# A change to a kernel

A Trainium2 kernel in Tile for eight cores. Each change is traced through the code before it is run; then its result is given, and at the end why.

## The inputs

From the reference program:

~~~python
kernel_name = 'mk_seq_preln_d1_jaxref_r4_521079'
_drawn_inputs = setup_float32
def setup_float32(seed: int=0):
    np.random.seed(seed)
    _w = jnp.asarray
    def _L0_attn_setup():
        import jax, jax.numpy as jnp
        import numpy as np
        import math
        HIDDEN = 256
        HEADS = 16
        HEAD_DIM = HIDDEN // HEADS
        MAX_POS = 512
        BATCH = 2
        SEQ = 512
        key = jax.random.key(0)
        ks = jax.random.split(key, 8)
        s = 0.02
        return {'hidden_states': jax.random.normal(ks[0], (BATCH, SEQ, HIDDEN), jnp.float32), 'Wq': jax.random.normal(ks[1], (HIDDEN, HIDDEN), jnp.float32) * s, 'bq': jnp.zeros((HIDDEN,), jnp.float32), 'Wk': jax.random.normal(ks[2], (HIDDEN, HIDDEN), jnp.float32) * s, 'bk': jnp.zeros((HIDDEN,), jnp.float32), 'Wv': jax.random.normal(ks[3], (HIDDEN, HIDDEN), jnp.float32) * s, 'bv': jnp.zeros((HIDDEN,), jnp.float32), 'dist_emb': jax.random.normal(ks[4], (2 * MAX_POS - 1, HEAD_DIM), jnp.float32) * s}
    _L0_attn_in = _L0_attn_setup()
    def _L0_ffn_setup():
        import jax, jax.numpy as jnp
        import numpy as np
        TOP_K = 2
        key = jax.random.key(0)
        ks = jax.random.split(key, 7)
        B, L, D, H, E, S = (2, 512, 256, 128, 16, 512)
        s = lambda fan_in: (1.0 / np.sqrt(fan_in)).astype(np.float32)
        return {'x': jax.random.normal(ks[0], (B, L, D), jnp.float32), 'gate_w': jax.random.normal(ks[1], (E, D), jnp.float32) * s(D), 'w1': jax.random.normal(ks[2], (E, H, D), jnp.float32) * s(D), 'w2': jax.random.normal(ks[3], (E, D, H), jnp.float32) * s(H), 'sfc1': jax.random.normal(ks[4], (S, D), jnp.float32) * s(D), 'sfc2': jax.random.normal(ks[5], (S, D), jnp.float32) * s(D), 'sfc3': jax.random.normal(ks[6], (D, S), jnp.float32) * s(S)}
    _L0_ffn_in = _L0_ffn_setup()
    _d = {'L0_attn_hidden_states': _L0_attn_in['hidden_states'], 'L0_attn_Wq': _L0_attn_in['Wq'], 'L0_attn_bq': _L0_attn_in['bq'], 'L0_attn_Wk': _L0_attn_in['Wk'], 'L0_attn_bk': _L0_attn_in['bk'], 'L0_attn_Wv': _L0_attn_in['Wv'], 'L0_attn_bv': _L0_attn_in['bv'], 'L0_attn_dist_emb': _L0_attn_in['dist_emb'], 'L0_ffn_gate_w': _L0_ffn_in['gate_w'], 'L0_ffn_w1': _L0_ffn_in['w1'], 'L0_ffn_w2': _L0_ffn_in['w2'], 'L0_ffn_sfc1': _L0_ffn_in['sfc1'], 'L0_ffn_sfc2': _L0_ffn_in['sfc2'], 'L0_ffn_sfc3': _L0_ffn_in['sfc3']}
    _x0 = _d['L0_attn_hidden_states']
    _d['L0_attn_hidden_states'] = jax.random.normal(jax.random.fold_in(jax.random.key(0), 1), (8, 1024, 256), dtype=_x0.dtype)
    del _x0
    return _d
def setup_float32(seed=0):
    import zlib
    import numpy as np
    out = dict(_drawn_inputs(seed))
    spreads = {'L0_attn_bq': (0.0, 0.8), 'L0_attn_bk': (0.0, 0.8), 'L0_attn_bv': (0.0, 0.1)}
    factors = {'L0_attn_Wq': 3.877, 'L0_attn_Wk': 3.768, 'L0_attn_dist_emb': 8.0}
    for name, (base, spread) in spreads.items():
        noise = np.random.default_rng([zlib.crc32(name.encode()), seed]).standard_normal(out[name].shape)
        drawn = base * np.exp(spread * noise) if base else spread * noise
        out[name] = jnp.asarray(drawn.astype(out[name].dtype))
    for name, factor in factors.items():
        out[name] = (out[name] * factor).astype(out[name].dtype)
    return out
def setup_inputs():
    return {k: jnp.asarray(v).astype(jnp.bfloat16) for k, v in setup_float32(0).items()}
~~~

## The kernel

This version passes the check below.

~~~python
import concourse.bass as bass
from concourse import mybir
BF = mybir.dt.bfloat16
F32 = mybir.dt.float32
F16 = mybir.dt.float16
A = mybir.AluOpType
AF = mybir.ActivationFunctionType
EPS = 1e-5
def input_shard_spec():
    return {"L0_attn_hidden_states": (("core_a", "core_b", "hbm"), None, None)}
def affine_band(nc, t, n, width, pattern_step):
    nc.gpsimd.memset(t, 1.0)
    nc.gpsimd.affine_select(out=t, in_=t, compare_op=A.is_ge, fill=0.0, base=0,
                            pattern=[[-width, n]], channel_multiplier=1)
    nc.gpsimd.affine_select(out=t, in_=t, compare_op=A.is_ge, fill=0.0, base=width - 1,
                            pattern=[[width, n]], channel_multiplier=-1)
def layernorm(nc, pool, dst, src, n):
    st = pool.tile([128, n, 6], F32, name="ln_st")
    mv = pool.tile([128, n, 2], F32, name="ln_mv")
    rs = pool.tile([128, n], F32, name="ln_rs")
    for i in range(n):
        nc.vector.bn_stats(st[:, i, :], src[:, i, :])
        nc.vector.bn_aggr(mv[:, i, :], st[:, i, :])
    ve = pool.tile([128, 2, n], F32, name="ln_ve")
    nc.gpsimd.memset(ve[:, 1, :], -0.5)
    nc.vector.tensor_scalar(ve[:, 0, :], mv[:, :, 1], EPS, None, op0=A.add)
    nc.gpsimd.tensor_tensor(rs[:], ve[:, 0, :], ve[:, 1, :], op=A.pow)
    for i in range(n):
        nc.vector.tensor_scalar(dst[:, i, :], src[:, i, :], mv[:, i, 0:1], rs[:, i:i + 1],
                                op0=A.subtract, op1=A.mult)
KE_MAX = 60.0
SUM_MIN = 1e-3
SUM_MAX = 1e26
def guarded_attention(tc, ident, mask, T1, T2, KM1, QTr, QT, KT, V, x_d, x2):
    nc = tc.nc
    def mm(o, l, r, start=True, stop=True):
        nc.tensor.matmul(o, l, r, start=start, stop=stop, skip_group_check=True)
    with tc.sbuf_pool(name="ga", bufs=1) as wp, tc.psum_pool(name="gps", bufs=1) as ps:
        with tc.For_i(0, 8) as i:
            qr = wp.tile([128, 16, 16], BF, name="qr")
            nc.vector.tensor_copy(qr[:], QTr[:, bass.ds(i * 16, 16), :])
            qt = wp.tile([128, 2, 128], BF, name="qt")
            nc.vector.tensor_copy(qt[:], QT[:, :, bass.ds(i * 128, 128)])
            t2 = wp.tile([128, 1144], BF, name="t2")
            nc.vector.tensor_copy(t2[:], T2[:, bass.ds(i * 128, 1144)])
            t1 = wp.tile([128, 1144], BF, name="t1")
            nc.vector.tensor_copy(t1[:], T1[:, bass.ds(896 - i * 128, 1144)])
            a = wp.tile([128, 16, 8, 16], BF, name="ga_q1")
            b = wp.tile([128, 2, 8, 128], BF, name="ga_q2")
            for j in range(8):
                nc.vector.tensor_scalar(a[:, :, j, :], qr[:], mask[:, j:j + 1], None, op0=A.mult)
                nc.vector.tensor_scalar(b[:, :, j, :], qt[:], mask[:, j:j + 1], None, op0=A.mult)
            sc = wp.tile([128, 8, 16, 128], F32, name="sc")
            for kb in range(8):
                for g in range(4):
                    kt = ps.tile([128, 4, 128], F32, name="gkt", bufs=2)
                    for w in range(4):
                        p = 16 * kb + 4 * g + w
                        mm(kt[:, w, :], KM1[:, p, :, :].rearrange("r j h -> r (j h)"),
                           t2[:, 1016 - 8 * p:1016 - 8 * p + 128])
                    sg = wp.tile([128, 4, 128], F32, name="gsg", bufs=2)
                    nc.vector.tensor_copy(sg[:], kt[:])
                    for w in range(4):
                        pl = 4 * g + w
                        nc.sync.dma_start(out=sc[8 * pl:8 * pl + 8, kb, :, :].rearrange("k h q -> k (h q)"), in_=sg[:, w, :])
                for g in range(4):
                    st = ps.tile([128, 512], F32, name="gst", bufs=2)
                    bank = st[:].rearrange("k (h p j) -> k h p j", h=16, j=8)
                    for w in range(4):
                        pl = 4 * g + w
                        x0 = 120 - 8 * pl + 128 * kb
                        mm(bank[:, :, w, :], t1[:, x0:x0 + 128], a[:, pl, :, :].rearrange("r j h -> r h j"),
                           start=(w == 0), stop=False)
                    for c in range(2):
                        mm(st[:, c * 256:(c + 1) * 256], KT[:, c, kb * 128:(kb + 1) * 128],
                           b[:, c, :, 32 * g:32 * g + 32], start=False, stop=(c == 1))
                    s_v = sc[:, kb, :, 32 * g:32 * g + 32]
                    nc.vector.tensor_tensor(s_v, st[:].rearrange("k (h q) -> k h q", h=16), s_v, op=A.add)
            mx = wp.tile([128, 2048], F32, name="mx")
            nc.vector.tensor_tensor(mx[:], sc[:, 0, :, :].rearrange("k h q -> k (h q)"),
                                    sc[:, 1, :, :].rearrange("k h q -> k (h q)"), op=A.max)
            for kb in range(2, 8):
                nc.vector.tensor_tensor(mx[:], mx[:], sc[:, kb, :, :].rearrange("k h q -> k (h q)"), op=A.max)
            ma = wp.tile([128, 2048], BF, name="ma")
            nc.gpsimd.partition_all_reduce(ma[:], mx[:], 128, bass.bass_isa.ReduceOp.max)
            acc = ps.tile([128, 512], F32, name="gacc")
            for kb in range(8):
                s_v = sc[:, kb, :, :].rearrange("k h q -> k (h q)")
                nc.vector.tensor_tensor(s_v, s_v, ma[:], op=A.subtract)
                pr = wp.tile([128, 16, 128], BF, name="gp")
                nc.scalar.activation(pr[:].rearrange("k h q -> k (h q)"), s_v, AF.Exp)
                for h in range(16):
                    mm(acc[:, h * 17:(h + 1) * 17], pr[:, h, :], V[:, kb, h, :], start=(kb == 0 and h == 0), stop=(kb == 7))
            av = acc[:, 0:272].rearrange("q (h e) -> q h e", e=17)
            rc = wp.tile([128, 16], F32, name="grc")
            nc.vector.reciprocal(rc[:], av[:, :, 16])
            cx = wp.tile([128, 16, 16], F32, name="gcx")
            nc.vector.tensor_tensor(cx[:], av[:, :, 0:16], rc[:].unsqueeze(2).broadcast_to([128, 16, 16]), op=A.mult)
            xb = wp.tile([128, 1, 256], BF, name="gxb")
            nc.sync.dma_start(out=xb[:], in_=x_d.rearrange("(b p) c -> p b c", p=128)[:, bass.ds(i, 1), :])
            nc.vector.tensor_tensor(x2[:, bass.ds(i, 1), :].rearrange("p o c -> p (o c)"), cx[:].rearrange("q h d -> q (h d)"),
                                    xb[:].rearrange("p o c -> p (o c)"), op=A.add)
def kernel(tc, ins, outs):
    nc = tc.nc
    x_d = ins["L0_attn_hidden_states"][0]
    out_d = outs[0]
    def mm(o, l, r, start=True, stop=True):
        nc.tensor.matmul(o, l, r, start=start, stop=stop, skip_group_check=True)
    with tc.sbuf_pool(name="const", bufs=1) as cp, tc.tile_pool(name="dr", bufs=1, space=bass.MemoryType.DRAM) as dpool:
        ident = cp.tile([128, 128], BF, name="ident")
        anti = cp.tile([128, 128], BF, name="anti")
        mask = cp.tile([128, 8], F32, name="mask")
        ones = cp.tile([1, 128], BF, name="ones")
        onef = cp.tile([128, 1], F32, name="onef")
        iota = cp.tile([128, 16], F32, name="iota")
        x2 = cp.tile([128, 8, 256], F32, name="x2")
        xT = cp.tile([128, 2, 1024], BF, name="xT")
        w1T = cp.tile([128, 2, 2048], BF, name="w1T")
        w2T = cp.tile([128, 1, 4096], BF, name="w2T")
        s1T = cp.tile([128, 2, 512], BF, name="s1T")
        s2T = cp.tile([128, 2, 512], BF, name="s2T")
        s3T = cp.tile([128, 4, 256], BF, name="s3T")
        gwT = cp.tile([128, 2, 16], BF, name="gwT")
        gd = dpool.tile([16, 1024], BF, name="gd")
        class Prep:
            def __init__(self, pool, blk):
                self.pool, self.blk = pool, blk
            def t(self, shape, dt, name):
                return self.pool.tile(shape, dt, name="pr_" + name, tag="pr_" + name, bufs=2)
            def norm_a(self):
                st = self.t([128, 6], F32, "st")
                nc.vector.bn_stats(st[:], x2[:, self.blk, :])
                self.mv = self.t([128, 2], F32, "mv")
                nc.vector.bn_aggr(self.mv[:], st[:])
            def norm_b(self):
                ve = self.t([128, 2], F32, "ve")
                nc.gpsimd.memset(ve[:, 1:2], -0.5)
                nc.vector.tensor_scalar(ve[:, 0:1], self.mv[:, 1:2], EPS, None, op0=A.add)
                self.rs = self.t([128, 1], F32, "rs")
                nc.gpsimd.tensor_tensor(self.rs[:], ve[:, 0:1], ve[:, 1:2], op=A.pow)
            def norm(self):
                self.norm_a()
                self.norm_b()
            def norm2(self):
                blk, mv, rs = self.blk, self.mv, self.rs
                xn = self.t([128, 256], BF, "xn")
                nc.vector.tensor_scalar(xn[:], x2[:, blk, :], mv[:, 0:1], rs[:], op0=A.subtract, op1=A.mult)
                self.xn = xn
            def turn(self):
                blk = self.blk
                nc.sync.dma_start_transpose(out=xT[:, :, blk * 128:(blk + 1) * 128], in_=self.xn[:])
            def logits(self, dst, fresh):
                blk = self.blk
                self.lg = dst
                for c in range(2):
                    mm(dst, xT[:, c, blk * 128:(blk + 1) * 128], gwT[:, c, :], start=(fresh and c == 0), stop=(c == 1))
            def gate_steps(self):
                blk = self.blk
                lg = self.t([128, 16], F32, "lg")
                m8 = self.t([128, 8], F32, "m8")
                ix = self.t([128, 8], mybir.dt.uint32, "ix")
                xf = self.t([128, 2], F32, "xf")
                w = self.t([128, 4], F32, "w")
                g2 = self.t([128, 2, 16], F32, "g2")
                ds = self.t([128, 32], BF, "ds")
                dt = self.t([32, 128], BF, "dt")
                def a():
                    nc.gpsimd.memset(ds[:, 16:32], 0.0)
                    nc.vector.tensor_copy(lg[:], self.lg)
                    nc.vector.max(m8[:], lg[:])
                def b():
                    nc.vector.max_index(ix[:], m8[:], lg[:])
                    nc.vector.tensor_copy(xf[:], ix[:, 0:2])
                    nc.vector.tensor_tensor(w[:, 2:3], m8[:, 0:1], m8[:, 1:2], op=A.subtract)
                def c():
                    nc.scalar.activation(w[:, 3:4], w[:, 2:3], AF.Tanh, scale=0.5)
                def d():
                    nc.vector.tensor_scalar(w[:, 0:1], w[:, 3:4], 0.5, 0.5, op0=A.mult, op1=A.add)
                    nc.vector.tensor_scalar(w[:, 1:2], w[:, 3:4], -0.5, 0.5, op0=A.mult, op1=A.add)
                def e():
                    for k in range(2):
                        nc.vector.tensor_scalar(g2[:, k, :], iota[:], xf[:, k:k + 1], w[:, k:k + 1], op0=A.is_equal, op1=A.mult)
                def f():
                    nc.vector.tensor_tensor(ds[:, 0:16], g2[:, 0, :], g2[:, 1, :], op=A.add)
                def g():
                    for k in range(4):
                        nc.vector.transpose(dt[:, 32 * k:32 * k + 32], ds[32 * k:32 * k + 32, :])
                    nc.gpsimd.dma_start(out=gd[:, blk * 128:(blk + 1) * 128], in_=dt[0:16, :])
                return [a, b, c, d, e, f, g]
            def gates(self):
                for step in self.gate_steps():
                    step()
        with tc.sbuf_pool(name="att", bufs=1) as ap:
            T1 = ap.tile([128, 2048], BF, name="T1")
            T2 = ap.tile([128, 2048], BF, name="T2")
            KM1 = ap.tile([128, 128, 8, 16], BF, name="KM1")
            QTr = ap.tile([128, 128, 16], BF, name="QTr")
            QT = ap.tile([128, 2, 1024], BF, name="QT")
            KT = ap.tile([128, 2, 1024], BF, name="KT")
            V = ap.tile([128, 8, 16, 17], BF, name="V")
            KTr = ap.tile([128, 128, 16], BF, name="KTr")
            B2n = ap.tile([128, 16, 16], BF, name="B2n")
            bnd = ap.tile([128, 2], F32, name="bnd")
            okk = ap.tile([1, 1], F32, name="okk")
            den = ap.tile([128, 8, 16], F32, name="den")
            flag = ap.tile([1, 1], mybir.dt.int32, name="flag")
            with tc.sbuf_pool(name="attw", bufs=1) as wp, \
                    tc.psum_pool(name="psS", bufs=2) as psS, tc.psum_pool(name="psK", bufs=2) as psK, \
                    tc.psum_pool(name="psA", bufs=1) as psA:
                def slot(shape, name, dt=BF):
                    return wp.tile(shape, dt, name=name, tag="eKE", bufs=6)
                def bank2(shape, name, dt=F32):
                    return psS.tile(shape, dt, name=name, tag="st")
                def bank1(shape, name, k, dt=F32):
                    return psA.tile(shape, dt, name=name, tag=f"acc{k % 2}")
                WT = wp.tile([128, 3, 2, 256], BF, name="WT", tag="QM1", bufs=3)
                bias = wp.tile([1, 3, 256], BF, name="bias", tag="QM2", bufs=3)
                xx = slot([128, 2, 8, 256], "xx")
                x_sb, xn = xx[:, 0], xx[:, 1]
                for g in range(2):
                    nc.sync.dma_start(out=x_sb[:, 4 * g:4 * g + 4, :], in_=x_d.rearrange("(p j) c -> p j c", j=8)[:, 4 * g:4 * g + 4, :])
                E_d = ins["L0_attn_dist_emb"]
                nc.scalar.dma_start(out=B2n[:, 0:4, :], in_=E_d[511:1023, :].rearrange("(m p) d -> p m d", p=128))
                nc.scalar.dma_start(out=B2n[:, 4:11, :], in_=E_d[0:896, :].rearrange("(m p) d -> p m d", p=128))
                nc.scalar.dma_start(out=B2n[:, 12:16, :], in_=E_d[1022:1023, :].unsqueeze(1).broadcast_to([128, 4, 16]))
                nc.scalar.dma_start(out=B2n[:, 11, :], in_=E_d[1022:1023, :].broadcast_to([128, 16]))
                nc.scalar.dma_start(out=B2n[0:127, 11, :], in_=E_d[896:1023, :])
                bcol = wp.tile([128, 2, 2], BF, name="bcol")
                bcf = wp.tile([128, 2, 2], F32, name="bcf")
                for i in (1, 0, 2):
                    nc.gpsimd.dma_start(out=bias[:, i, :], in_=ins["L0_attn_b" + "qkv"[i]][:].unsqueeze(0))
                for i in (1, 0, 2):
                    nc.sync.dma_start_transpose(out=WT[:, i, :, :], in_=ins["L0_attn_W" + "qkv"[i]][:, :])
                for i in (0, 1):
                    nc.gpsimd.dma_start(out=bcol[:, i, :], in_=ins["L0_attn_b" + "qk"[i]][:].rearrange("(c p) -> p c", p=128))
                nc.gpsimd.memset(ident[:], 0.0)
                nc.gpsimd.affine_select(out=ident[:], in_=ident[:], compare_op=A.not_equal, fill=1.0,
                                        base=0, pattern=[[-1, 128]], channel_multiplier=1)
                nc.gpsimd.memset(anti[:], 0.0)
                nc.gpsimd.affine_select(out=anti[:], in_=anti[:], compare_op=A.not_equal, fill=1.0,
                                        base=-127, pattern=[[1, 128]], channel_multiplier=1)
                affine_band(nc, mask[:], 8, 16, 0)
                nc.vector.memset(ones[:], 1.0)
                nc.vector.memset(onef[:], 1.0)
                nc.gpsimd.iota(iota[:], pattern=[[1, 16]], base=0, channel_multiplier=0, allow_small_or_imprecise_dtypes=True)
                BB = slot([16, 2, 2048], "BB")
                def table(rev):
                    for m4 in range(4):
                        tb = bank1([16, 512], "tb", m4)
                        for i in range(4):
                            m = 4 * m4 + i
                            mm(tb[:, i * 128:(i + 1) * 128], B2n[:, 15 - m if rev else m, :], anti[:] if rev else ident[:])
                        nc.scalar.copy(BB[:, int(rev), m4 * 512:(m4 + 1) * 512], tb[:])
                    for j in range(8):
                        if rev:
                            nc.gpsimd.dma_start(out=T1[16 * j:16 * j + 16, 0:2040], in_=BB[:, 1, 8 - j:8 - j + 2040])
                        else:
                            nc.sync.dma_start(out=T2[16 * j:16 * j + 16, 0:2040], in_=BB[:, 0, 7 - j:7 - j + 2040])
                table(False)
                layernorm(nc, wp, xn, x_sb, 8)
                for i in range(2):
                    nc.vector.tensor_scalar(bcf[:, i, :], bcol[:, i, :], (1.0, 0.25)[i], None, op0=A.mult)
                xnT = slot([128, 2, 1024], "xnT")[:]
                xnTj = xnT.rearrange("h c (p j) -> h c j p", j=8)
                for c in range(2):
                    for g in range(2):
                        tp = bank1([128, 4, 128], "tp", g, BF)
                        for j in range(4):
                            nc.tensor.transpose(tp[:, j, :], xn[:, 4 * g + j, c * 128:(c + 1) * 128], ident[:])
                        if c == 0:
                            nc.vector.tensor_copy(xnTj[:, c, 4 * g:4 * g + 4, :], tp[:])
                        else:
                            nc.scalar.copy(xnTj[:, c, 4 * g:4 * g + 4, :], tp[:])
                QKn = slot([128, 2, 16, 8, 16], "QKn")
                def natural(i, gs=(0, 1)):
                    for g in gs:
                        q = bank2([128, 4, 256], "nat")
                        for j in range(4):
                            mm(q[:, j, :], ones[0:1, 0:128], bias[:, i, :], start=(j % 2 == 0), stop=False)
                            for c in range(2):
                                mm(q[:, j, :], xnTj[:, c, 4 * g + j, :], WT[:, i, c, :], start=False, stop=(c == 1))
                        dst = QKn[:, i, :, 4 * g:4 * g + 4, :]
                        src = q[:].rearrange("p j (h d) -> p h j d", d=16)
                        if g == 0:
                            nc.scalar.copy(dst, src)
                        else:
                            nc.vector.tensor_copy(dst, src)
                def byrow(i, dst):
                    for h8 in range(2):
                        tp = bank2([128, 8, 128], "tp", BF)
                        for h in range(8):
                            nc.tensor.transpose(tp[:, h, :], QKn[:, i, h8 * 8 + h, :, :].rearrange("p j d -> p (j d)"), ident[:])
                        if h8 == 0:
                            nc.scalar.copy(dst[:, :, 0:8], tp[:].rearrange("r h p -> r p h"))
                        else:
                            nc.vector.tensor_copy(dst[:, :, 8:16], tp[:].rearrange("r h p -> r p h"))
                def km_mask(k0, k1):
                    for j in range(8):
                        nc.vector.tensor_scalar(KM1[:, 16 * k0:16 * k1, j, :], KTr[:, 16 * k0:16 * k1, :], mask[:, j:j + 1], None, op0=A.mult)
                qm1, qm2 = {}, {}
                def prep_jobs(s, act=range(8)):
                    def q1(j):
                        if j == 0:
                            qm1[s] = wp.tile([128, 16, 8, 16], BF, name="QM1", tag="QM1", bufs=3)
                        nc.vector.tensor_scalar(qm1[s][:, :, j, :], QTr[:, 16 * s:16 * s + 16, :], mask[:, j:j + 1], None, op0=A.mult)
                    def q2(j):
                        if j == 0:
                            qm2[s] = wp.tile([128, 2, 8, 128], BF, name="QM2", tag="QM2", bufs=3)
                        o, i = qm2[s][:, :, j, :], QT[:, :, 128 * s:128 * s + 128]
                        if j in act:
                            nc.scalar.mul(o, i, mask[:, j:j + 1])
                        else:
                            nc.vector.tensor_scalar(o, i, mask[:, j:j + 1], None, op0=A.mult)
                    return [lambda j=j: q1(j) for j in range(8)], [lambda j=j: q2(j) for j in range(8)]
                def prep_q1(s):
                    for f in prep_jobs(s, ())[0]:
                        f()
                def prep_q2(s):
                    for f in prep_jobs(s, (0, 2, 4))[1]:
                        f()
                natural(1)
                byrow(1, KTr)
                km_mask(0, 1)
                table(True)
                def transposed(i, dst, sc, co, hf, k, q=None):
                    if q is None:
                        q = bank1([128, 512], "qt", k)[:]
                    for c in range(2):
                        mm(q, WT[:, i, c, co * 128:(co + 1) * 128], xnT[:, c, hf * 512:(hf + 1) * 512], start=(c == 0), stop=(c == 1))
                    o = dst[:, co, hf * 512:(hf + 1) * 512]
                    if k == 0:
                        nc.scalar.activation(o, q, AF.Identity, bias=bcf[:, i, co:co + 1], scale=sc)
                    else:
                        nc.vector.tensor_scalar(o, q, sc, bcf[:, i, co:co + 1], op0=A.mult, op1=A.add)
                def transposed_pair(i, dst, sc, hf):
                    q = bank2([128, 2, 512], "qt2")
                    for co in range(2):
                        transposed(i, dst, sc, co, hf, co, q[:, co, :])
                def values(kb2):
                    q = bank1([128, 2, 256], "v", kb2)
                    for kk in range(2):
                        kb = 2 * kb2 + kk
                        mm(q[:, kk, :], ones[0:1, 0:128], bias[:, 2, :], start=(kk == 0), stop=False)
                        for c in range(2):
                            mm(q[:, kk, :], xnT[:, c, kb * 128:(kb + 1) * 128], WT[:, 2, c, :], start=False, stop=(c == 1))
                    src = q[:].rearrange("p k (h d) -> p k h d", d=16)
                    if kb2 % 2 == 0:
                        nc.scalar.copy(V[:, 2 * kb2:2 * kb2 + 2, :, 0:16], src)
                    else:
                        nc.vector.tensor_copy(V[:, 2 * kb2:2 * kb2 + 2, :, 0:16], src)
                eKE = {}
                def summed(c, kb):
                    return kb % 2 == 1 and (c, kb) not in ((0, 1), (3, 7))
                def ke_half(c, kb, u, hh):
                    g = summed(c, kb)
                    dt = F16 if g else BF
                    if u == 0 and hh == 0:
                        eKE[c, kb] = slot([128, 16, 256], "eKE", dt)
                    dst = eKE[c, kb]
                    kt = psK.tile([128, 2, 256], F32, name="kt")
                    for i in range(2):
                        p = 16 * kb + 4 * u + 2 * hh + i
                        x0 = 256 * c + 1016 - 8 * p
                        mm(kt[:, i, :], KM1[:, p, :, :].rearrange("r j h -> r (j h)"), T2[:, x0:x0 + 256])
                    sg = wp.tile([128, 2, 256], dt, name="sg", tag="sg", bufs=10)
                    if g and hh == 1 and u % 2 == 1:
                        nc.scalar.copy(sg[:], kt[:])
                    elif g:
                        nc.vector.tensor_copy(sg[:], kt[:])
                    else:
                        nc.scalar.activation(sg[:], kt[:], AF.Exp)
                    for i in range(2):
                        pl = 4 * u + 2 * hh + i
                        eng = nc.sync if i % 2 == 0 else nc.gpsimd
                        eng.dma_start(out=dst[8 * pl:8 * pl + 8, :, :].rearrange("k h q -> k (h q)"), in_=sg[:, i, :])
                def ke_pair(n, hh):
                    c, m, u = units[n]
                    ke_half(c, 2 * m, u, hh)
                    ke_half(c, 2 * m + 1, u, hh)
                acc = {}
                pt = {}
                def s_unit(c, kb, u):
                    sub, ul = u // 2, u % 2
                    st = psS.tile([128, 2, 512], F32, name="st")
                    for b in range(2):
                        bank = st[:, b, :].rearrange("k (h p j) -> k h p j", h=16, j=8)
                        for pp_ in range(4):
                            pl = 8 * u + 4 * b + pp_
                            p = 32 * c + pl
                            x0 = 1016 - 8 * p + 128 * kb
                            mm(bank[:, :, pp_, :], T1[:, x0:x0 + 128],
                               qm1[2 * c + sub][:, pl - 16 * sub, :, :].rearrange("r j h -> r h j"), start=(pp_ == 0), stop=False)
                        for cc in range(2):
                            ql = 64 * u + 32 * b
                            mm(st[:, b, cc * 256:(cc + 1) * 256], KT[:, cc, kb * 128:(kb + 1) * 128],
                               qm2[2 * c + sub][:, cc, :, ql - 128 * sub:ql - 128 * sub + 32], start=False, stop=(cc == 1))
                    s_v = st[:].rearrange("k b (h q) -> k b h q", h=16)
                    def views():
                        if ul == 0:
                            pt[c, kb, sub] = wp.tile([128, 16, 128], BF, name="p", tag="p", bufs=4)
                        return (pt[c, kb, sub][:, :, 64 * ul:64 * ul + 64].rearrange("k h (b q) -> k b h q", b=2),
                                eKE[c, kb][:, :, 64 * u:64 * u + 64].rearrange("k h (b q) -> k b h q", b=2))
                    if summed(c, kb):
                        def first():
                            e_v = eKE[c, kb][:, :, 64 * u:64 * u + 64].rearrange("k h (b q) -> k b h q", b=2)
                            nc.vector.tensor_tensor(s_v, s_v, e_v, op=A.add)
                        def second():
                            p_v, e_v = views()
                            nc.scalar.activation(p_v, s_v, AF.Exp)
                    else:
                        eS = wp.tile([128, 2, 16, 32], BF, name="eS", tag="eS", bufs=2)
                        def first():
                            nc.scalar.activation(eS[:].rearrange("k b h q -> k (b h q)"), st[:].rearrange("k b n -> k (b n)"), AF.Exp)
                        def second():
                            p_v, e_v = views()
                            nc.vector.tensor_tensor(p_v, eS[:], e_v, op=A.mult)
                    return first, second
                def pv(n, c, kb, sub):
                    if kb == 0:
                        acc[c, sub] = psA.tile([128, 512], F32, name=f"acc{sub}", tag=f"acc{sub}")
                    for h in range(16):
                        mm(acc[c, sub][:, h * 17:(h + 1) * 17], pt[c, kb, sub][:, h, :], V[:, kb, h, :],
                           start=(kb == 0 and h == 0), stop=(kb == 7))
                    if kb == 7:
                        finish(n + 1, c, sub)
                later = []
                def finish(n, c, sub):
                    blk = 2 * c + sub
                    av = acc[c, sub][:, 0:272].rearrange("q (h e) -> q h e", e=17)
                    rc = wp.tile([128, 16], F32, name="rc", tag="rc", bufs=2)
                    cx = wp.tile([128, 16, 16], F32, name="cx", tag="cx", bufs=2)
                    pr = Prep(wp, blk)
                    def a():
                        nc.vector.tensor_copy(den[:, blk, :], av[:, :, 16])
                        if blk == 7:
                            check_sums()
                        nc.vector.reciprocal(rc[:], av[:, :, 16])
                    def b():
                        nc.vector.tensor_tensor(cx[:], av[:, :, 0:16], rc[:].unsqueeze(2).broadcast_to([128, 16, 16]), op=A.mult)
                    def d():
                        nc.vector.tensor_tensor(x2[:, blk, :], cx[:].rearrange("q h d -> q (h d)"), xb[blk][:], op=A.add)
                    t = 2 * n
                    steps = [(t, a), (t + 1, b), (t + 2, d)]
                    if c < 3:
                        steps += [(t + 3, pr.norm_a), (t + 4, pr.norm_b), (t + 6, pr.norm2), (t + 8, pr.turn),
                                  (t + 15, lambda: pr.logits(acc[c + 1, sub][:, 272:288], False))]
                        for k, at in enumerate((16, 17, 19, 20, 21, 22, 23)):
                            steps.append((t + at, lambda k=k: pr.gs[k]()))
                        steps.append((t + 15.5, lambda: setattr(pr, "gs", pr.gate_steps())))
                    later.extend(steps)
                def check_sums():
                    lo = wp.tile([128, 8, 16], F32, name="lo")
                    nc.vector.tensor_scalar(lo[:], den[:], SUM_MIN, None, op0=A.is_ge)
                    nc.vector.scalar_tensor_tensor(lo[:], den[:], SUM_MAX, lo[:], op0=A.is_le, op1=A.mult)
                    ok = wp.tile([128, 1], F32, name="ok")
                    nc.vector.tensor_reduce(ok[:], lo[:], axis=mybir.AxisListType.XY, op=A.min)
                    cnt = psS.tile([1, 1], F32, name="cnt", tag="st")
                    mm(cnt[:], ok[:], onef[:])
                    nc.vector.tensor_scalar(flag[:], cnt[:], okk[:], 127.5, op0=A.mult, op1=A.is_lt)
                def ke_bound(t0):
                    ab = wp.tile([128, 16, 16], F32, name="ab")
                    sse = wp.tile([128, 16], F32, name="sse")
                    sk = wp.tile([128, 3, 4], F32, name="sk")
                    mx = wp.tile([1, 2], F32, name="bmx")
                    X = mybir.AxisListType.X
                    steps = [lambda: nc.vector.scalar_tensor_tensor(ab[:], B2n[:], -1.0, B2n[:], op0=A.mult, op1=A.max),
                             lambda: nc.vector.tensor_reduce(sse[:], ab[:], axis=X, op=A.add),
                             lambda: nc.vector.tensor_reduce(bnd[:, 1:2], sse[:], axis=X, op=A.max)]
                    for g in range(4):
                        kg = KTr[:, 32 * g:32 * g + 32, :].rearrange("r p h -> r (p h)")
                        steps.append(lambda g=g, kg=kg: nc.vector.tensor_reduce(sk[:, 0, g:g + 1], kg, axis=X, op=A.max))
                        steps.append(lambda g=g, kg=kg: nc.vector.tensor_reduce(sk[:, 1, g:g + 1], kg, axis=X, op=A.min))
                    steps += [lambda: nc.vector.tensor_scalar(sk[:, 2, :], sk[:, 1, :], -1.0, None, op0=A.mult),
                              lambda: nc.vector.tensor_tensor(sk[:, 0, :], sk[:, 0, :], sk[:, 2, :], op=A.max),
                              lambda: nc.vector.tensor_reduce(bnd[:, 0:1], sk[:, 0, :], axis=X, op=A.max)]
                    for k in range(2):
                        pad = wp.tile([128, 32], F32, name="bpad", bufs=2)
                        row = wp.tile([32, 128], F32, name="brow")
                        nc.gpsimd.memset(pad[:], 0.0)
                        steps.append(lambda k=k, pad=pad: nc.vector.tensor_copy(pad[:, 0:1], bnd[:, k:k + 1]))
                        def turn(pad=pad, row=row):
                            for g in range(4):
                                nc.vector.transpose(row[:, 32 * g:32 * g + 32], pad[32 * g:32 * g + 32, :])
                        steps.append(turn)
                        steps.append(lambda k=k, row=row: nc.vector.tensor_reduce(mx[:, k:k + 1], row[0:1, :], axis=X, op=A.max))
                    steps += [lambda: nc.vector.tensor_tensor(okk[:], mx[:, 0:1], mx[:, 1:2], op=A.mult),
                              lambda: nc.vector.tensor_scalar(okk[:], okk[:], KE_MAX, None, op0=A.is_le)]
                    for k, f in enumerate(steps):
                        later.append((t0 + k // 3, f))
                units = [(c, m, u) for c in range(4) for m in range(4) for u in range(4)]
                LEAD = 6
                xb = {}
                with tc.manual_schedule(engines={mybir.EngineType.PE, mybir.EngineType.Activation, mybir.EngineType.SP, mybir.EngineType.DVE}):
                    nc.gpsimd.memset(V[:], 1.0)
                    def ke(kb, u):
                        ke_half(0, kb, u, 0)
                        ke_half(0, kb, u, 1)
                    ke(0, 0)
                    natural(0, (0,))
                    km_mask(1, 2)
                    natural(0, (1,))
                    ke(0, 1)
                    byrow(0, QTr)
                    ke(0, 2)
                    transposed(0, QT, 1.0, 0, 0, 0)
                    transposed(0, QT, 1.0, 1, 0, 1)
                    ke(0, 3)
                    prep_q1(0)
                    transposed(1, KT, 0.25, 0, 0, 0)
                    transposed(1, KT, 0.25, 1, 0, 1)
                    ke(1, 0)
                    ke(1, 1)
                    prep_q2(0)
                    values(0)
                    ke(1, 2)
                    ke(1, 3)
                    km_mask(2, 4)
                    q11, q21 = prep_jobs(1, (0, 2, 4, 6))
                    extra = {0: [lambda: values(1), lambda: values(2), *q11, *q21[:4]],
                             1: [lambda: values(3), *q21[4:], lambda: km_mask(4, 6)],
                             3: [lambda: km_mask(6, 7), lambda: transposed_pair(1, KT, 0.25, 1)], 4: [lambda: km_mask(7, 8), lambda: transposed_pair(0, QT, 1.0, 1)]
}
                    todo = iter(range(4, 64))
                    pend = []
                    wl = [(gwT[:], ins["L0_ffn_gate_w"][:, :]), (s1T[:], ins["L0_ffn_sfc1"][:, :]),
                          (s2T[:], ins["L0_ffn_sfc2"][:, :]), (s3T[:], ins["L0_ffn_sfc3"][:, :])]
                    for e in range(0, 16, 4):
                        wl.append((w1T[:, :, e * 128:(e + 4) * 128], ins["L0_ffn_w1"][e:e + 4, :, :].rearrange("e h d -> (e h) d")))
                        wl.append((w2T[:, :, e * 256:(e + 4) * 256], ins["L0_ffn_w2"][e:e + 4, :, :].rearrange("e d h -> (e d) h")))
                    def run_later(n):
                        later.sort(key=lambda e: e[0])
                        while later and later[0][0] <= n:
                            later.pop(0)[1]()
                    before = []
                    jobs1, jobs2 = [], []
                    for n, (c, m, u) in enumerate(units):
                        it = 4 * m + u
                        nk = next(todo, None)
                        more = nk is not None
                        if more:
                            ke_pair(nk, 0)
                        for f in before:
                            f()
                        run_later(2 * n + 1)
                        if c < 3 and it == 4:
                            jobs1, jobs2 = prep_jobs(2 * c + 2)
                        if c < 3 and it == 14:
                            jobs1, jobs2 = prep_jobs(2 * c + 3)
                        k1 = 2 * (it % 2) if 4 <= it < 14 else 4 * (it % 2)
                        k2 = 2 * (1 - it % 2) if 4 <= it < 14 else 3 - 2 * (it % 2)
                        for f in jobs1[:k1]:
                            f()
                        jobs1 = jobs1[k1:]
                        f1, f2 = s_unit(c, 2 * m, u)
                        if more:
                            ke_pair(nk, 1)
                        f1()
                        g1, g2 = s_unit(c, 2 * m + 1, u)
                        g1()
                        before = [g2, f2]
                        if u % 2 == 1:
                            pend += [(n + 1, c, 2 * m, u // 2), (n + 2, c, 2 * m + 1, u // 2)]
                        while pend and pend[0][0] <= n:
                            pv(n, *pend.pop(0)[1:])
                        for f in extra.get(n, []):
                            f()
                        if n in (1, 2):
                            k = next(todo)
                            ke_pair(k, 0)
                            ke_pair(k, 1)
                        for f in jobs2[:k2]:
                            f()
                        jobs2 = jobs2[k2:]
                        if it == 10:
                            for sub in range(2):
                                b = 2 * c + sub
                                xb[b] = wp.tile([128, 256], BF, name="xb", tag="xb", bufs=4)
                                nc.sync.dma_start(out=xb[b][:], in_=x_d[b * 128:(b + 1) * 128, :])
                        if n == 56:
                            ke_bound(115)
                        if n >= 8 and n % 2 == 0 and wl:
                            o, w = wl.pop(0)
                            nc.sync.dma_start_transpose(out=o, in_=w)
                    for f in before:
                        f()
                    while pend:
                        run_later(2 * n + 3)
                        pv(n, *pend.pop(0)[1:])
                    run_later(10 ** 6)
            unsafe = nc.values_load(flag[0:1, 0:1], min_val=0, max_val=1)
            with tc.If(unsafe == 1):
                guarded_attention(tc, ident, mask, T1, T2, KM1, QTr, QT, KT, V, x_d, x2)
                with tc.sbuf_pool(name="gprep", bufs=1) as gp, tc.psum_pool(name="gprep_ps", bufs=2) as gps:
                    for blk in range(6):
                        pr = Prep(gp, blk)
                        pr.norm()
                        pr.norm2()
                        pr.turn()
                        lg = gps.tile([128, 16], F32, name="glg")
                        pr.logits(lg[:], True)
                        pr.gates()
        with tc.sbuf_pool(name="ffn", bufs=1) as fp, tc.psum_pool(name="fps", bufs=1) as ps:
            pieces = [(0, 512), (512, 384), (896, 128)]
            Gs = [fp.tile([128, 16, n], BF, name=f"G{t0}") for t0, n in pieces]
            def load_gates(i):
                t0, n = pieces[i]
                for e4 in range(4):
                    nc.sync.dma_start(out=Gs[i][:, 4 * e4:4 * e4 + 4, :],
                                      in_=gd[4 * e4:4 * e4 + 4, t0:t0 + n].unsqueeze(0).broadcast_to([128, 4, n]))
            load_gates(0)
            every = [fp.tile([128, 8, n * 2], BF, name=f"every{t0}") for t0, n in pieces]
            with tc.collective(replica_groups=[list(range(8))], shared_outs=[e[:] for e in every], sems=3) as cc:
                for i, (t0, n) in enumerate(pieces):
                    nt = n // 128
                    ts = slice(t0, t0 + n)
                    G = Gs[i]
                    ys = [ps.tile([128, 2, 256], F32, name=f"y{k}", tag=f"y{k}", bufs=2 - k) for k in range((nt + 1) // 2)]
                    def down(first, last, v, w):
                        for t4 in range(nt):
                            mm(ys[t4 // 2][:, t4 % 2, :], v[:, t4 * 128:(t4 + 1) * 128], w,
                               start=(first and t4 % 2 == 0), stop=last)
                    def up(wt, s, tag, bufs):
                        a = ps.tile([128, n], F32, name=tag, tag=tag, bufs=bufs)
                        for c in range(2):
                            mm(a[:], wt[:, c, s * 128:(s + 1) * 128], xT[:, c, ts], start=(c == 0), stop=(c == 1))
                        return a
                    def silu(a):
                        u = fp.tile([128, n], BF, name="u", tag="u", bufs=4)
                        nc.scalar.activation(u[:], a[:], AF.Silu)
                        return u
                    pend = []
                    for s in range(20):
                        if i == 0 and s == 4:
                            for blk in (6, 7):
                                pr = Prep(fp, blk)
                                pr.norm()
                                pr.norm2()
                                tp = ps.tile([128, 2, 128], BF, name="tp", tag="hB")
                                for c in range(2):
                                    nc.tensor.transpose(tp[:, c, :], pr.xn[:, c * 128:(c + 1) * 128], ident[:])
                                nc.vector.tensor_copy(xT[:, :, blk * 128:(blk + 1) * 128], tp[:])
                                lg = ps.tile([128, 16], F32, name="lg", tag="hB")
                                pr.logits(lg[:], True)
                                pr.gates()
                            load_gates(1)
                            load_gates(2)
                        if s < 4:
                            u = silu(up(s1T, s, "hA", 4))
                            b = up(s2T, s, "hB", 1)
                            v = fp.tile([128, n], BF, name="v", tag="v", bufs=4)
                            nc.vector.tensor_tensor(v[:], u[:], b[:], op=A.mult)
                            w = s3T[:, s, :]
                        else:
                            e = s - 4
                            u = silu(up(w1T, e, "hA", 4))
                            v = fp.tile([128, n], BF, name="v", tag="v", bufs=4)
                            nc.vector.tensor_tensor(v[:], u[:], G[:, e, :], op=A.mult)
                            w = w2T[:, 0, e * 256:(e + 1) * 256]
                        pend.append((s == 0, s == 19, v, w))
                        if len(pend) > 2:
                            down(*pend.pop(0))
                    while pend:
                        down(*pend.pop(0))
                    yo = fp.tile([128, nt, 256], BF, name=f"yo{t0}")
                    for k in range((nt + 1) // 2):
                        b0, m = t0 // 128 + 2 * k, min(2, nt - 2 * k)
                        nc.vector.tensor_tensor(yo[:, 2 * k:2 * k + m, :], ys[k][:, 0:m, :], x2[:, b0:b0 + m, :], op=A.add)
                    inc = cc.remote_dma_broadcast_einops(every[i][:], yo[:].rearrange("p b c -> p (b c)"),
                                                         remote_sem=cc.sems[i], repeat="R p f -> S p R f")
                    cc.wait_inc(cc.sems[i], inc, acquire=[every[i][:]])
                    for r in range(8):
                        eng = nc.sync if r % 2 == 0 else nc.scalar
                        eng.dma_start(out=out_d[r, t0:t0 + n, :].rearrange("(b p) c -> p b c", p=128),
                                      in_=every[i][:, r, :].rearrange("p (b c) -> p b c", c=256))
~~~

## The check

Each version is built for the chip and then run in the instruction-level simulator with its race detector on. The run must end, and the outputs must be finite and agree with the reference within bounds. A version can fail by a data race, a semaphore race, a deadlock, NaN or inf, wrong values, a read of memory that it has not written, or a refusal by the build. The simulator fills memory that was never written with NaN and refuses most reads of bytes that still belong to an earlier tile. Tile gives a tile its slot at its first write; tiles of one tag take their slots in the order in which the code first writes them, while other ready work may be reordered; a deadlock over slots is found when the kernel is built.

## Change 1, to the kernel above

~~~diff
--- before.py
+++ after.py
@@ -321,6 +321,7 @@
                 natural(1)
                 byrow(1, KTr)
                 km_mask(0, 1)
+                natural(0)
                 table(True)
                 def transposed(i, dst, sc, co, hf, k, q=None):
                     if q is None:
@@ -460,19 +461,18 @@
                 def ke_bound(t0):
                     ab = wp.tile([128, 16, 16], F32, name="ab")
                     sse = wp.tile([128, 16], F32, name="sse")
-                    sk = wp.tile([128, 3, 4], F32, name="sk")
                     mx = wp.tile([1, 2], F32, name="bmx")
                     X = mybir.AxisListType.X
                     steps = [lambda: nc.vector.scalar_tensor_tensor(ab[:], B2n[:], -1.0, B2n[:], op0=A.mult, op1=A.max),
                              lambda: nc.vector.tensor_reduce(sse[:], ab[:], axis=X, op=A.add),
                              lambda: nc.vector.tensor_reduce(bnd[:, 1:2], sse[:], axis=X, op=A.max)]
+                    kf = KTr[:].rearrange("r p h -> r (p h)")
                     for g in range(4):
-                        kg = KTr[:, 32 * g:32 * g + 32, :].rearrange("r p h -> r (p h)")
-                        steps.append(lambda g=g, kg=kg: nc.vector.tensor_reduce(sk[:, 0, g:g + 1], kg, axis=X, op=A.max))
-                        steps.append(lambda g=g, kg=kg: nc.vector.tensor_reduce(sk[:, 1, g:g + 1], kg, axis=X, op=A.min))
-                    steps += [lambda: nc.vector.tensor_scalar(sk[:, 2, :], sk[:, 1, :], -1.0, None, op0=A.mult),
-                              lambda: nc.vector.tensor_tensor(sk[:, 0, :], sk[:, 0, :], sk[:, 2, :], op=A.max),
-                              lambda: nc.vector.tensor_reduce(bnd[:, 0:1], sk[:, 0, :], axis=X, op=A.max)]
+                        kg = kf[:, 512 * g:512 * g + 512]
+                        steps.append(lambda kg=kg: nc.vector.scalar_tensor_tensor(kg, kg, -1.0, kg, op0=A.mult, op1=A.max))
+                    for w in (1024, 512, 256, 128):
+                        steps.append(lambda w=w: nc.vector.tensor_tensor(kf[:, 0:w], kf[:, 0:w], kf[:, w:2 * w], op=A.max))
+                    steps.append(lambda: nc.vector.tensor_reduce(bnd[:, 0:1], kf[:, 0:128], axis=X, op=A.max))
                     for k in range(2):
                         pad = wp.tile([128, 32], F32, name="bpad", bufs=2)
                         row = wp.tile([32, 128], F32, name="brow")
@@ -486,7 +486,7 @@
                     steps += [lambda: nc.vector.tensor_tensor(okk[:], mx[:, 0:1], mx[:, 1:2], op=A.mult),
                               lambda: nc.vector.tensor_scalar(okk[:], okk[:], KE_MAX, None, op0=A.is_le)]
                     for k, f in enumerate(steps):
-                        later.append((t0 + k // 3, f))
+                        later.append((t0 + 4 * k, f))
                 units = [(c, m, u) for c in range(4) for m in range(4) for u in range(4)]
                 LEAD = 6
                 xb = {}
@@ -496,31 +496,34 @@
                         ke_half(0, kb, u, 0)
                         ke_half(0, kb, u, 1)
                     ke(0, 0)
-                    natural(0, (0,))
+                    byrow(0, QTr)
                     km_mask(1, 2)
-                    natural(0, (1,))
                     ke(0, 1)
-                    byrow(0, QTr)
-                    ke(0, 2)
                     transposed(0, QT, 1.0, 0, 0, 0)
                     transposed(0, QT, 1.0, 1, 0, 1)
+                    ke(0, 2)
+                    prep_q1(0)
                     ke(0, 3)
-                    prep_q1(0)
                     transposed(1, KT, 0.25, 0, 0, 0)
                     transposed(1, KT, 0.25, 1, 0, 1)
                     ke(1, 0)
+                    prep_q2(0)
                     ke(1, 1)
-                    prep_q2(0)
                     values(0)
                     ke(1, 2)
+                    km_mask(2, 4)
+                    values(1)
                     ke(1, 3)
-                    km_mask(2, 4)
+                    for n in (4, 5):
+                        ke_pair(n, 0)
+                        ke_pair(n, 1)
                     q11, q21 = prep_jobs(1, (0, 2, 4, 6))
-                    extra = {0: [lambda: values(1), lambda: values(2), *q11, *q21[:4]],
-                             1: [lambda: values(3), *q21[4:], lambda: km_mask(4, 6)],
-                             3: [lambda: km_mask(6, 7), lambda: transposed_pair(1, KT, 0.25, 1)], 4: [lambda: km_mask(7, 8), lambda: transposed_pair(0, QT, 1.0, 1)]
-}
-                    todo = iter(range(4, 64))
+                    extra = {0: [*q11, lambda: values(2), *q21[:4]],
+                             1: [*q21[4:], lambda: values(3), lambda: km_mask(4, 5)],
+                             2: [lambda: km_mask(5, 6)],
+                             3: [lambda: transposed_pair(1, KT, 0.25, 1), lambda: km_mask(6, 7)],
+                             4: [lambda: transposed_pair(0, QT, 1.0, 1), lambda: km_mask(7, 8)]}
+                    todo = iter(range(6, 64))
                     pend = []
                     wl = [(gwT[:], ins["L0_ffn_gate_w"][:, :]), (s1T[:], ins["L0_ffn_sfc1"][:, :]),
                           (s2T[:], ins["L0_ffn_sfc2"][:, :]), (s3T[:], ins["L0_ffn_sfc3"][:, :])]
@@ -564,10 +567,6 @@
                             pv(n, *pend.pop(0)[1:])
                         for f in extra.get(n, []):
                             f()
-                        if n in (1, 2):
-                            k = next(todo)
-                            ke_pair(k, 0)
-                            ke_pair(k, 1)
                         for f in jobs2[:k2]:
                             f()
                         jobs2 = jobs2[k2:]
@@ -576,8 +575,8 @@
                                 b = 2 * c + sub
                                 xb[b] = wp.tile([128, 256], BF, name="xb", tag="xb", bufs=4)
                                 nc.sync.dma_start(out=xb[b][:], in_=x_d[b * 128:(b + 1) * 128, :])
-                        if n == 56:
-                            ke_bound(115)
+                        if n == 9:
+                            ke_bound(23)
                         if n >= 8 and n % 2 == 0 and wl:
                             o, w = wl.pop(0)
                             nc.sync.dma_start_transpose(out=o, in_=w)
~~~

### Trace

1. The diff, in order.
 - `natural(0)` moves up to just before `table(True)`. It touches QKn[:,0], the "st" banks, `bias` and `WT`.
 - `ke_bound`: `sk` goes. `KTr` is made absolute in place through `kf` and folded by max, ending in `bnd[:, 0:1]`. The steps are queued at `t0 + 4 * k`.
 - Preamble: `byrow(0, QTr)`, the `transposed` calls, `prep_q1/q2` and `km_mask(2, 4)` change order, `values(1)` moves ahead of the loop, and units 4 and 5 are emitted there.
 - `extra` is redistributed: `km_mask` pieces (4,5), (5,6), (6,7), (7,8) go at n = 1, 2, 3, 4. `todo` starts at 6.
 - The catch-up `if n in (1, 2)` block is removed.
 - `ke_bound(23)` is called at n == 9 in place of `ke_bound(115)` at n == 56.

2. `natural(0)` early. It writes `QKn[:, 0, :, 4 * g:4 * g + 4, :]` for g = 0, 1 and reads xnT, `WT[:, 0]` and `bias[:, 0]`, all traced in earlier code. It uses "st" tiles of [128,4,256] F32, 4 KiB, two banks each; two buffers make four banks. With psK at two and psA at two, that is eight banks, unchanged. `byrow(0, QTr)` comes after `ke(0, 0)`, so QKn[:,0] is written before it is read. Closed.

3. `ke_bound` operands. `kf` is a bf16 view of KTr, 2048 wide. `scalar_tensor_tensor(kg, kg, -1.0, kg, op0=A.mult, op1=A.max)` gives |k| exactly, with output and inputs on identical addresses. The folds at w = 1024, 512, 256 and 128 read [0:w] and [w:2w] and write [0:w]; the second input never overlaps the output. Two-input ops have no 2-port mode by the Trainium skill's VectorE page, so the half-split hazard does not arise. Both inputs start at partition 0, so the differing-quadrant hang does not apply. The result is max |k|, as before.

4. Does the destruction of KTr hurt a reader? KTr is read by `km_mask`, whose last call is in `extra[4]` at n = 4. `ke_bound` is called at n = 9, and its first step (time 23) runs at `run_later(2 * n + 1)` with n = 11. `guarded_attention` takes KM1 and not KTr. Closed.

5. Timing of `okk`. Steps: 3 + 4 + 4 + 1 + 3·2 + 2 = 20, so the last time is 23 + 76 = 99, run at n = 49. `check_sums` runs only for blk 7, after the final `pv`. In `later`, list order is kept by a stable sort and times rise with k, so `bnd` columns precede the `pad` copies. "brow" has one buffer; row 0 is reduced before row 1 is first written. Closed.

6. Slots of tag "eKE" (6). Held first: xx, BB, xnT, QKn, eKE(0,0), eKE(0,1). xx, BB and QKn free for eKE(0,2), (0,3) and (0,4). eKE(0,5) is first written at unit 8, while xnT lives to n = 4 (`transposed_pair(0, ...)`) and eKE(0,0) until `before` at n = 4. The SP queue stalls on that write. Sg tiles then waiting: (5,0,0), (4,0,1), (5,0,1), four of unit 9 at n = 3, two of unit 10's hh = 0 at n = 4: nine, against `bufs=10`. `before` at n = 4 follows and frees eKE(0,0) and eKE(0,1). No wl or xb transfer on SP falls in between (those begin at n = 8 and it = 10). No cycle.

7. Tags QM1 and QM2. WT and bias hold one slot each. `qm1[2]` is first written at n = 5 (k1 = 0 at it = 4, 2 at it = 5), after WT's last read at n = 4. `qm2[2]` comes at the end of n = 4, after `values(3)` at n = 1. `qm1[1]` and `qm2[1]` are complete by n = 1 and are first read at n = 2 (sub = 1). Closed.

8. `values`. Calls 0 and 1 come before the loop, 2 at n = 0, 3 at n = 1, alternating acc0 and acc1. The first `pv` is at n = 2 (`pend` entry n + 1 from n = 1), so the accumulators are free and V is complete.

9. Producers of KM1 against its readers. `ke_half` reads `KM1[:, p, :, :]` with `p = 16 * kb + 4 * u + 2 * hh + i`, and `km_mask(k0, k1)` writes p from 16·k0 to 16·k1 − 1. So block kb needs the call covering kb.
 - kb 0: `km_mask(0, 1)` before the loop. kb 1: `km_mask(1, 2)` after `ke(0, 0)`, before `ke(1, 0)`.
 - kb 2, 3: `km_mask(2, 4)` before `for n in (4, 5)`. Units 4 and 5 are (c 0, m 1), kb 2 and 3. Good.
 - n = 0: `nk` = 6, m 1, kb 2 and 3. n = 1: `nk` = 7, the same.
 - n = 2: `nk` = 8. units[8] is c = 0, m = 2, u = 0, so `ke_pair` does kb 4 and kb 5.

10. Is kb 5 ready at n = 2? `ke_pair(nk, 0)` is the first work of the trip, and `ke_pair(nk, 1)` follows `s_unit(c, 2 * m, u)`. kb 4 was masked by `km_mask(4, 5)` in `extra[1]` at the end of n = 1. kb 5 is masked by `extra[2]`'s `km_mask(5, 6)`, which runs at `for f in extra.get(n, [])`, later in the same trip n = 2. The reads are p = 80, 81 (hh 0) and 82, 83 (hh 1), and all four precede the only writer of KM1[:, 80:96].
 The old version masked 4 to 5 in one call at n = 1, `km_mask(4, 6)`, ahead of unit 8.

11. Can ordering rescue it? Tile derives dependencies from the order in which accesses are traced. A read traced before the write makes the later write wait on the read (WAR); nothing makes the matmul wait for the DVE write. PE and DVE are also in the manual schedule and keep code order. KM1 is a `bufs=1` tile with no memset; its only writer is `km_mask`. Hence on every schedule the PE loads KM1[:, 80..83] as stationary data that was never written.

12. Remaining places. kb 6 and 7 are first needed by unit 12 at n = 6, masked at n = 3 and n = 4: fine. KT's and QT's second halves are written at n = 3 and n = 4 and first read when s_unit reaches kb 4 at n = 8, and at c = 2: fine.

13. Weighing. Every place but one closes. The read of KM1[:, 80:84] before `km_mask(5, 6)` is certain and is met at trip n = 2, long before any output. The unwritten bytes hold NaN in the simulator and would spread through eKE(0,5) into the scores, but the first event is the read of unwritten memory itself. The forecast is a failure by a read of never-written memory, with NaN as its lesser-ranked outward form.

Verdict before the run: it reads memory that it has not written, or goes out of bounds (chance of passing: 3 in 100).

### Result

The version read memory that it had not written, or went out of bounds.

~~~text
concourse.bass_interp.WorkerFailure: Worker process crashed during simulation: 1 (exit code 1), 2 (exit code 1), 3 (exit code 1), 4 (exit code 1), 5 (exit code 1), 6 (exit code 1), 7 (exit code 1), 8 (exit code 1)
Worker 1 raised RuntimeError: Attempt to read data for sbuf tensor KM1_119 (id: 22) accessed memory that's uninitialized
(The other workers' errors are in this exception's `raised`, and on stderr.)
~~~

## Trying a fix

Step 10 found this fault. The message's `KM1_119` is the `KM1` tile: unit 8's `ke_half` for kb 5 reads p = 80 to 83 at n = 2, before `km_mask(5, 6)`. A repair must put that mask before unit 8; the n = 1 entry already masks kb 4.

~~~diff
--- before.py
+++ after.py
@@ -520,6 +520,5 @@
                     q11, q21 = prep_jobs(1, (0, 2, 4, 6))
                     extra = {0: [*q11, lambda: values(2), *q21[:4]],
-                             1: [*q21[4:], lambda: values(3), lambda: km_mask(4, 5)],
-                             2: [lambda: km_mask(5, 6)],
+                             1: [*q21[4:], lambda: values(3), lambda: km_mask(4, 6)],
                              3: [lambda: transposed_pair(1, KT, 0.25, 1), lambda: km_mask(6, 7)],
                              4: [lambda: transposed_pair(0, QT, 1.0, 1), lambda: km_mask(7, 8)]}
~~~

`km_mask(4, 6)` at n = 1 writes KM1[:, 64:96] before unit 8 reads it, and unit 12 at n = 6 follows both later masks. The patch adds no tile. `eKE(0,5)` waits for a slot until `before` at n = 4, with nine `sg` tiles held out of ten. The in-place folding of `KTr` starts after its last mask. Both counts close, so a pass is likely. Chance of passing: 88 in 100.

The patched version passed the check.

The run confirms that masking kb 5 at n = 1 removes the uninitialized read and that no further fault shows in the simulator; the patched version was not run on a chip. The patch cures the fault. It gives up one part of the change, the split of the masks for kb 4 and kb 5 over two trips. The code shows no other place to mend: unit 12 at n = 6 follows both of its masks.

## Why change 1 failed

The deciding rule, never read unwritten memory, is the checker's and the message's. Before the change, `km_mask(4, 6)` at n = 1 stood ahead of unit 8 and protected the same matmul. By the code a chip would be harmed too: the PE would load whatever those SBUF bytes held, spoiling eKE(0,5) (not run).

The trace in hindsight. The forecast was right, and step 10 decided it. Step 12 is false where it has QT's second half first read "at c = 2": `prep_jobs(2 * c + 2)` at c = 1, it = 4 builds s = 4, whose `q2` jobs read QT from column 512 at the end of trip n = 20. That is still after the write at n = 4, so its conclusion stands. The patched version keeps the in-place fold of `KTr`, the earlier `ke_bound(23)` and the removed catch-up block, and its passing run settles the doubts of steps 3 to 6 for the simulator. No second fault was named.

To carry over. When a change moves work ahead in a software pipeline and splits its producer over trips, recompute which unit each trip issues and check that every write it reads, here the mask calls for both its key blocks, is traced before the unit's matmuls. An earlier place in the same trip would do; a call after the unit in that trip is too late.
